# A change to a kernel

A Trainium2 kernel in raw Bass. Each change is traced through the code before it is run; then its result is given, and at the end why.

## The inputs

From the reference program:

~~~python
kernel_name = 'mk_adaln_ffn_d1_seqx_r4_1ecc4f'
~~~

The reference program's inputs, by name, type and shape:

~~~text
x: float32 [8, 256, 1024]
itok_B_2_6: int32 [8]
L0_cond_W_gate: float32 [2752, 1024]
L0_cond_W_up: float32 [2752, 1024]
L0_cond_W_down: float32 [1024, 2752]
L0_cond_A_gate: float32 [1, 16, 16, 1024]
L0_cond_B_gate: float32 [1, 16, 2752, 16]
L0_cond_A_up: float32 [1, 16, 16, 1024]
L0_cond_B_up: float32 [1, 16, 2752, 16]
L0_cond_A_down: float32 [1, 16, 16, 2752]
L0_cond_B_down: float32 [1, 16, 1024, 16]
L0_ffn_W_gate: float32 [1024, 8]
L0_ffn_b_gate: float32 [8]
L0_ffn_W_e: float32 [8, 1024, 1024]
L0_ffn_b_e: float32 [8, 1024]
~~~

## The kernel

This version passes the check below. Parts that the changes do not touch are left out, as marked.

~~~python
from contextlib import ExitStack
import concourse.bass as bass
from concourse import mybir
F32 = mybir.dt.float32
F32R = mybir.dt.float32r
BF16 = mybir.dt.bfloat16
I32 = mybir.dt.int32
U32 = mybir.dt.uint32
ALU = mybir.AluOpType
ACT = mybir.ActivationFunctionType
AX = mybir.AxisListType
T = 2048
H = 1024
F = 2752
NG = 4
NC = 22
NU = 65
S2 = 43
NE = 8
NB = 39
NBP = 40
RW = 3
XAT = [S2 + 4, S2 + 7, S2 + 10, S2 + 13]
class Jobs:
    def __init__(self):
        self.jobs = []
    def add(self, key, fn, *args):
        self.jobs.append((key, len(self.jobs), fn, args))
    def run(self, eng):
        for _, _, fn, args in sorted(self.jobs, key=lambda j: j[:2]):
            fn(eng, *args)
def unit_gate(g, c):
    return g * NU + 2 * c
def unit_up(g, c):
    return g * NU + (2 * c + 1 if c < NC - 1 else 2 * c)
def unit_down(g, h, j):
    return g * NU + S2 + 11 * h + j
def piece_list():
    out = [("x", 0, i) for i in range(4)]
    for g in range(NG):
        for n in range(NU):
            if g + 1 < NG and n in XAT:
                out.append(("x", g + 1, XAT.index(n)))
            out.append(("w", g, n))
    for e in range(NE):
        for k in range(8):
            out.append(("e", e, k))
    return out
def build(nc, xp, xn, wp, agu, bgu, bdn, itok, wgt, bg, we, be, cst_f, cst_i, ident_d, ut_d, out):
    pieces = piece_list()
    at = {p: i for i, p in enumerate(pieces)}
    NW = len(pieces) - 64
    ctx = ExitStack()
    with ctx:
        def sb(name, shape, dt):
            return ctx.enter_context(nc.sbuf_tensor(name, shape, dt))
        def sem(name):
            return ctx.enter_context(nc.semaphore(name))
        XO, AO = 0, 8192
        BO = AO + 21 * 1024 + 512
        LO = BO + 2 * 512
        LA = 38 * 32 + 96
        RN = LO + 2 * LA
        R = sb("R", [128, RN], F32R)
        ring = sb("ring", [128, RW * 2048], F32R)
        TT = sb("TT", [96, 3, 512], F32R)
        raw = sb("raw", [128, RW, 1024], F32)
        braw = sb("braw", [96, 2, 512], F32)
        araw = sb("araw", [128, 2, 608], F32)
        ybuf = sb("ybuf", [128, 4, 1024], F32)
        sbuf2 = sb("sbuf2", [128, 4, 512], F32)
        ytp = sb("ytp", [128, 1024], F32)
        ident = sb("ident", [128, 128], F32)
# ... lines 74 to 76 left out
        wg_s = sb("wg_s", [128, 8, 8], F32)
        bg_s = sb("bg_s", [128, 8], F32)
        Lg = sb("Lg", [128, 16, 8], F32)
# ... lines 80 to 88 left out
        meta = sb("meta", [128, 128], I32)
# ... lines 90 to 92 left out
        PS = ctx.enter_context(nc.psum_tensor("PS", [128, 8, 512], F32))
        def x_t(part, k):
            return R[:, XO + part * 4096 + k * 512: XO + part * 4096 + (k + 1) * 512]
        def act_t(c, part):
            o = AO + c * 1024 + part * 512
            return R[:, o:o + 512]
        def b_t(slot):
            return R[0:96, BO + slot * 512: BO + (slot + 1) * 512]
        def a_t(b):
            return R[:, LO + b * LA: LO + (b + 1) * LA]
        def ring_t(n, part):
            o = (n % RW) * 2048 + part * 1024
            return ring[:, o:o + 1024]
        def s_w_t(e, k, part):
            o = (e % 2) * 16384 + k * 2048 + part * 1024
            return R[:, o:o + 1024]
        s_c = sem("s_c")
        s_cb = sem("s_cb")
        s_init = sem("s_init")
        s_idx = sem("s_idx")
        s_raw = [sem(f"s_raw{i}") for i in range(RW)]
        s_hi, s_lo = sem("s_hi"), sem("s_lo")
        s_pe = sem("s_pe")
# ... lines 116 to 122 left out
        s_ya, s_yd = sem("s_ya"), sem("s_yd")
        s_yst = sem("s_yst")
        s_lt, s_lc, s_lg, s_L = sem("s_lt"), sem("s_lc"), sem("s_lg"), sem("s_L")
# ... lines 126 to 134 left out
        y_d = nc.dram_tensor("y_scratch", (T, H), F32).ap()
# ... lines 136 to 148 left out
        def _(sp):
            def load(i):
                kind, a, b = pieces[i]
                if i >= RW:
                    sp.wait_ge(s_lo, i - RW + 1)
                if kind == "x":
                    src = xp[a * 4 + b]
                elif kind == "w":
                    src = wp[b]
                else:
                    src = we[a, b]
                sp.dma_start(raw[:, i % RW, :], src).then_inc(s_raw[i % RW], 16)
            sp.dma_start(raw[:, 0, :], xp[0]).then_inc(s_raw[0], 16)
            sp.dma_start(lorai[:, :], itok.partition_broadcast(128)).then_inc(s_c, 16)
            sp.dma_start(ci[:, :], cst_i).then_inc(s_c, 16)
            for i in range(1, RW):
                load(i)
            for dst, src in ((ident[:, :], ident_d), (ut[:, :], ut_d), (cf[:, :], cst_f), (wg_s[:, :, :], wgt),
                             (bg_s[:, :], bg.partition_broadcast(128))):
                sp.dma_start(dst, src).then_inc(s_cb, 16)
            for i in range(RW, len(pieces)):
                load(i)
        pool = Jobs()
        def ioa(ap):
            return bass.IndirectOffsetOnAxis(ap=ap, axis=0)
        def gather_a(e, g):
            if g == 0:
                e.wait_ge(s_idx, 3)
            else:
                e.wait_ge(s_ll, 2 * g)
            for b in range(2):
                e.indirect_dma_start(out=araw[:, b, :], out_offset=None, in_=agu,
                                     in_offset=ioa(idx_a[:, 2 * g + b:2 * g + b + 1])).then_inc(s_ar, 16)
        def gather_b(e, g, i):
            n = g * 26 + i
            if n >= 2:
                e.wait_ge(s_bl, n - 1)
            if i < NC:
                for b in range(2):
                    e.indirect_dma_start(out=braw[:, n % 2, b * 256:(b + 1) * 256], out_offset=None, in_=bgu,
                                         in_offset=ioa(idx_b[0:96, 2 * g + b, i:i + 1])).then_inc(s_braw[n % 2], 16)
            else:
                h, b = divmod(i - NC, 2)
                e.indirect_dma_start(out=braw[:, n % 2, :], out_offset=None, in_=bdn,
                                     in_offset=ioa(idx_d[0:96, 2 * g + b, h:h + 1])).then_inc(s_braw[n % 2], 16)
        def braw_value(n):
            return 16 * sum(2 if m % 26 < NC else 1 for m in range(n % 2, n + 1, 2))
        def b_use(g, i):
            if i < NC:
                return unit_up(g, i)
            return unit_down(g, (i - NC) // 2, 10)
        def store_y(e, g):
            e.wait_ge(s_ya, 4 * (g + 1))
            e.wait_ge(s_yd, 4 * (g + 1))
            e.dma_start(y_d[g * 512:(g + 1) * 512, :].rearrange("(t p) n -> p t n", p=128),
                        ybuf[:, :, :]).then_inc(s_yst, 16)
        def copy_x(e, g):
            e.dma_start(out[g * 512:(g + 1) * 512, :], xn[g * 512:(g + 1) * 512, :]).then_inc(s_x0, 16)
            if g == 0:
                e.dma_start(out[T:T + 128, :], xn[0:128, :]).then_inc(s_x0, 16)
        for g in range(NG):
            pool.add(g * NU - 30, gather_a, g)
            for i in range(26):
                n = g * 26 + i
                p2 = n - 2
                pool.add(b_use(p2 // 26, p2 % 26) - 6 if n >= 2 else -20, gather_b, g, i)
            pool.add(g * NU + 10, lambda e, g=g: (e.wait_ge(s_pe, g * NU + 6), copy_x(e, g)))
            pool.add(g * NU + NU - 0.5, store_y, g)
        def gather_y(e, b):
            if b == 0:
                e.wait_ge(s_yst, 16 * NG)
                e.wait_ge(s_pm, 2)
                e.wait_ge(s_x0, 16 * (NG + 1))
                e.wait_ge(s_lt, 16)
            if b >= 3:
                e.wait_ge(s_tp, b - 2)
            e.indirect_dma_start(out=ybuf[:, b % 3, :], out_offset=None, in_=y_d,
                                 in_offset=ioa(gidx[:, b:b + 1])).then_inc(s_gd[b % 3], 16)
        def y_lo(e, b):
            e.wait_ge(s_tc, b + 1)
            e.tensor_tensor(ring_t(b % 2, 1), ytp[:, :], ring_t(b % 2, 0), ALU.subtract).then_inc(s_tlo, 1)
        def scatter(e, b):
            e.wait_ge(s_zr, b + 1)
            if b:
                e.wait_ge(s_sc, 16 * b)
            e.indirect_dma_start(out=out, out_offset=ioa(sidx[:, b:b + 1]),
                                 in_=sbuf2[:, 2 * (b % 2):2 * (b % 2) + 2, :].rearrange("p a n -> p (a n)"),
                                 in_offset=None, compute_op=ALU.add).then_inc(s_sc, 16)
        act = Jobs()
        dve = Jobs()
        def arrived(e, i):
            e.wait_ge(s_raw[i % RW], 16 * (i // RW + 1))
        def piece_dst(i, part):
            kind, a, b = pieces[i]
            if kind == "x":
                o = XO + part * 4096 + b * 1024
                return R[:, o:o + 1024]
            return ring_t(a * NU + b, part)
        def split_hi(e, i):
            kind, a, b = pieces[i]
            arrived(e, i)
            if kind == "w":
                n = a * NU + b
                if n >= RW:
                    e.wait_ge(s_pe, n - RW + 1)
            elif a > 0:
                e.wait_ge(s_pe, (a - 1) * NU + S2)
            e.activation(piece_dst(i, 0), raw[:, i % RW, :], ACT.Copy).then_inc(s_hi, 1)
        def split_lo(e, i):
            e.wait_ge(s_hi, i + 1)
            e.tensor_tensor(piece_dst(i, 1), raw[:, i % RW, :], piece_dst(i, 0), ALU.subtract).then_inc(s_lo, 1)
        for i, (kind, a, b) in enumerate(pieces[:NW]):
            if kind == "w":
                key = a * NU + b - RW
            else:
                key = -5 + i * 0.01 if a == 0 else (a - 1) * NU + XAT[b] - RW - 0.1
            if kind == "w" and a == 0 and b < RW:
                key = -3 + b * 0.1
            act.add(key + 0.5, split_hi, i)
            dve.add(key + 0.55, split_lo, i)
        def grp(ap, off):
            return ap[:, 0:38 * 32].rearrange("p (q m) -> p q m", m=32)[:, :, off:off + 16]
        def a_hi(e, g):
            e.wait_ge(s_ar, 32 * (g + 1))
            e.wait_ge(s_init, 1)
            if g:
                e.wait_ge(s_pe, unit_down(g - 1, 0, 1) + 1)
            for b in range(2):
                e.activation(grp(a_t(b), 0), araw[:, b, :].rearrange("p (q m) -> p q m", m=16),
                             ACT.Copy).then_inc(s_lh, 1)
        def a_lo(e, g):
            for b in range(2):
                e.wait_ge(s_lh, 2 * g + b + 1)
                e.tensor_tensor(grp(a_t(b), 16), araw[:, b, :].rearrange("p (q m) -> p q m", m=16),
                                grp(a_t(b), 0), ALU.subtract).then_inc(s_ll, 1)
        def b_hi(e, n):
            e.wait_ge(s_braw[n % 2], braw_value(n))
            if n >= 2:
                e.wait_ge(s_pe, b_use((n - 2) // 26, (n - 2) % 26) + 1)
            e.activation(b_t(n % 2), braw[:, n % 2, :], ACT.Copy).then_inc(s_bh, 1)
        def b_lo(e, n):
            e.wait_ge(s_bh, n + 1)
            m = b_t(n % 2)[32:64, :]
            e.tensor_tensor(m, braw[32:64, n % 2, :], m, ALU.subtract).then_inc(s_bl, 1)
        def t_hi(e, g):
            e.wait_ge(s_t, 2 * g + 1)
            for q in range(2):
                for r in range(2):
                    e.activation(TT[32 * r:32 * r + 32, q, :], PS[32 * q:32 * q + 32, 2, :], ACT.Copy,
                                 scale=0.5).then_inc(s_th, 1)
        def t_lo(e, g):
            e.wait_ge(s_th, 6 * g + 4)
            for q in range(2):
                e.scalar_tensor_tensor(out=TT[64:96, q, :], in0=PS[32 * q:32 * q + 32, 2, :], scalar=0.5,
                                       in1=TT[0:32, q, :], op0=ALU.mult, op1=ALU.subtract).then_inc(s_tl, 1)
        def td_hi(e, g):
            e.wait_ge(s_t, 2 * g + 2)
            for r in range(2):
                e.activation(TT[32 * r:32 * r + 32, 2, :], PS[0:32, 4, :], ACT.Copy, scale=0.5).then_inc(s_th, 1)
        def td_lo(e, g):
            e.wait_ge(s_th, 6 * g + 6)
            e.scalar_tensor_tensor(out=TT[64:96, 2, :], in0=PS[0:32, 4, :], scalar=0.5, in1=TT[0:32, 2, :],
                                   op0=ALU.mult, op1=ALU.subtract).then_inc(s_tl, 1)
        def silu(e, g, c):
            n = g * NC + c
            e.wait_ge(s_pe, unit_gate(g, c) + 1)
            if n >= 2:
                e.wait_ge(s_a, n - 1)
            bank = 2 * (c % 2)
            if c < NC - 1:
                e.activation(sbuf2[:, c % 2, :], PS[:, bank, :], ACT.Silu).then_inc(s_silu, 1)
            else:
                e.wait_ge(s_act, n)
                e.activation(sbuf2[0:64, c % 2, :], PS[0:64, bank, :], ACT.Silu).then_inc(s_silu, 1)
                e.activation(sbuf2[0:64, 2, :], PS[64:128, bank, :], ACT.Copy).then_inc(s_u21, 1)
        def gated(e, g, c):
            n = g * NC + c
# ... lines 326 to 328 left out
            if c < NC - 1:
                e.wait_ge(s_pe, unit_up(g, c) + 1)
                e.tensor_tensor(sbuf2[:, 2 + c % 2, :], sbuf2[:, c % 2, :], PS[:, 2 * (c % 2) + 1, :],
                                ALU.mult).then_inc(s_a, 1)
            else:
                e.wait_ge(s_u21, g + 1)
                e.tensor_tensor(sbuf2[0:64, 2 + c % 2, :], sbuf2[0:64, c % 2, :], sbuf2[0:64, 2, :],
                                ALU.mult).then_inc(s_a, 1)
        def act_hi(e, g, c):
            n = g * NC + c
            e.wait_ge(s_a, n + 1)
            p = 128 if c < NC - 1 else 64
            e.activation(act_t(c, 0)[0:p, :], sbuf2[0:p, 2 + c % 2, :], ACT.Copy).then_inc(s_ah, 1)
        def act_lo(e, g, c):
            n = g * NC + c
            e.wait_ge(s_ah, n + 1)
            if c < NC - 1:
                dst, p = act_t(c, 1), 128
            else:
                dst, p = act_t(c, 0)[64:128, :], 64
            e.tensor_tensor(dst, sbuf2[0:p, 2 + c % 2, :], act_t(c, 0)[0:p, :], ALU.subtract).then_inc(s_act, 1)
        def y_out(e, g, h, tt, s):
            if tt < 3:
                e.wait_ge(s_z, g * 6 + h * 3 + tt + 1)
            else:
                e.wait_ge(s_pe, unit_down(g, h, 10) + 1)
            if g and h == 0:
                e.wait_ge(s_yst, 16 * g)
                e.wait_ge(s_lt, 4 * g)
            dst = ybuf[:, tt, h * 512:(h + 1) * 512]
            if s is s_ya:
                e.activation(dst, PS[:, 4 * h + tt, :], ACT.Copy).then_inc(s, 1)
            else:
                e.tensor_copy(dst, PS[:, 4 * h + tt, :]).then_inc(s, 1)
        def lt_copy(e, q):
            e.wait_ge(s_lt, q + 1)
            if q:
                e.wait_ge(s_lg, q)
            e.activation(ytp[:, :], PS[:, 5:7, :].rearrange("p a n -> p (a n)"), ACT.Copy).then_inc(s_lc, 1)
        def l_add(e, q):
            e.wait_ge(s_lg, q + 1)
            if q == 0:
                e.wait_ge(s_cb, 80)
            e.tensor_tensor(Lg[:, q, :], PS[:, 7, 0:8], bg_s[:, :], ALU.add).then_inc(s_L, 1)
            e.wait_ge(s_L, 3 * q + 1)
            e.max(mx[:, q, :], Lg[:, q, :]).then_inc(s_L, 1)
            e.wait_ge(s_L, 3 * q + 2)
            e.max_index(mi[:, q, :], mx[:, q, :], Lg[:, q, :]).then_inc(s_L, 1)
        for g in range(NG):
            a_key = -4.9 if g == 0 else unit_down(g - 1, 0, 3)
            act.add(a_key, a_hi, g)
            dve.add(a_key, a_lo, g)
            act.add(g * NU - 0.45, t_hi, g)
            dve.add(g * NU - 0.44, t_lo, g)
            act.add(unit_down(g, 0, 0) + 0.6, td_hi, g)
            dve.add(unit_down(g, 0, 0) + 0.61, td_lo, g)
            for i in range(26):
                n = g * 26 + i
                key = -0.45 + 0.01 * n if n < 2 else b_use((n - 2) // 26, (n - 2) % 26) + 0.7
                act.add(key, b_hi, n)
                dve.add(key + 0.01, b_lo, n)
            for c in range(NC):
                act.add(unit_gate(g, c) + 0.1, silu, g, c)
                dve.add(unit_up(g, c) + 0.2, gated, g, c)
                act.add(unit_up(g, c) + 0.3, act_hi, g, c)
                dve.add(unit_up(g, c) + 0.4, act_lo, g, c)
            for h in range(2):
                for tt in range(4):
                    (dve if tt % 2 else act).add(unit_down(g, h, 10) + 0.2, y_out, g, h, tt, s_yd if tt % 2 else s_ya)
            for tt in range(4):
                q = 4 * g + tt
                key = (g + 1) * NU + 2 * tt + 1 + 0.05
                act.add(key, lt_copy, q)
                dve.add(key + 1, l_add, q)
        bias_raw = araw[:, :, :].rearrange("p b n -> p (b n)")[:, 0:1024]
        bias = R[:, 32768:33792]
        def load_bias(e):
            e.wait_ge(s_ll, 2 * NG)
            e.memset(bias_raw, 0.0).then_inc(s_b0, 1)
            e.wait_ge(s_b0, 1)
            e.dma_start(bias_raw[0:8, :], be).then_inc(s_bd, 16)
            e.dma_start(bias_raw[32:40, :], be).then_inc(s_bd, 16)
        def bias_hi(e):
            e.wait_ge(s_bd, 32)
            e.wait_ge(s_pe, NG * NU)
            e.activation(bias, bias_raw, ACT.Copy).then_inc(s_bias, 1)
        def bias_lo(e):
            e.wait_ge(s_bias, 1)
            e.tensor_tensor(bias[32:64, :], bias_raw[32:64, :], bias[32:64, :], ALU.subtract).then_inc(s_bias, 1)
# ... lines 418 to 420 left out
        def blk_hi(e, b):
            e.wait_ge(s_tp, b + 1)
            if b >= 2:
                e.wait_ge(s_blk, b)
            if b == 0:
                e.wait_ge(s_pm, 2)
                e.wait_ge(s_meta, 1)
            tp = PS[:, 2 * (b % 2):2 * (b % 2) + 2, :].rearrange("p a n -> p (a n)")
            if b:
                e.wait_ge(s_tlo, b)
            e.activation(ytp[:, :], tp, ACT.Copy)
            e.activation(ring_t(b % 2, 0), tp, ACT.Copy).then_inc(s_tc, 1)
        def blk_out(e, b):
            e.wait_ge(s_blk, b + 2)
            if b >= 2:
                e.wait_ge(s_sc, 16 * (b - 1))
            z = PS[:, 4 + 2 * (b % 2):6 + 2 * (b % 2), :]
            e.activation(sbuf2[:, 2 * (b % 2):2 * (b % 2) + 2, :], z, ACT.Relu, scale=0.5).then_inc(s_zr, 1)
# ... lines 439 to 453 left out
        def _(e):
            act.run(e)
            for b in range(NB):
                blk_hi(e, b)
                if b:
                    blk_out(e, b - 1)
            blk_out(e, NB - 1)
        RT = ytp
        OB = ring[:, 0:32 * NBP].rearrange("p (q b) -> p q b", b=NBP)
        OR = ring[:, 32 * NBP:32 * NBP + 4096].rearrange("p (q r) -> p q r", r=128)
        @block.vector
        def _(e):
            n = [0]
            def link(ins):
                n[0] += 1
                ins.then_inc(s_v, 1)
                e.wait_ge(s_v, n[0])
# ... lines 471 to 478 left out
            e.scalar_tensor_tensor(out=idx_d[:, :, :], in0=l3.to_broadcast([128, 8, 2]), scalar=32.0,
                                   in1=cD.rearrange("p (o c) -> p o c", o=1).to_broadcast([128, 8, 2]),
                                   op0=ALU.mult, op1=ALU.add).then_inc(s_idx, 3)
            dve.run(e)
            def bc(ap, shape):
                return ap.to_broadcast(shape)
            idf = RT[:, 0:32].rearrange("p (t s) -> p t s", s=2)
            oh = [RT[:, 32 + 128 * s:160 + 128 * s].rearrange("p (t e) -> p t e", e=8) for s in range(2)]
            e.wait_ge(s_L, 48)
            link(e.tensor_copy(idf, mi[:, :, 0:2]))
            for s in range(2):
# ... lines 490 to 520 left out
            OB4 = OB.rearrange("p (t s) b -> p t (s b)", s=2)
            link(e.tensor_tensor(OB4, OB4, bc(tok1.rearrange("p (t o) -> p t o", o=1), [128, 16, 2 * NBP]), ALU.mult))
            for i in range(4):
                e.tensor_tensor(OR[:, 8 * i:8 * i + 8, :], bc(io128.rearrange("p (o r) -> p o r", o=1), [128, 8, 128]),
                                bc(rf[:, 8 * i:8 * i + 8].rearrange("p (q o) -> p q o", o=1), [128, 8, 128]),
                                ALU.is_equal).then_inc(s_oh, 1)
            eb = RT[:, 672:712]
            cm2 = RT[:, 0:320].rearrange("p (b e) -> p b e", e=8)
            link(e.tensor_tensor(cm2, bc(io40.rearrange("p (b o) -> p b o", o=1), [128, NBP, 8]),
                                 bc(cb.rearrange("p (o e) -> p o e", o=1), [128, NBP, 8]), ALU.is_ge))
            link(e.tensor_reduce(eb, cm2, AX.X, ALU.add))
            link(e.tensor_scalar(eb, eb, 7.0, None, ALU.min))
            link(e.tensor_copy(meta[:, 80:80 + NBP], eb))
            link(e.tensor_scalar(meta[:, 0:NBP], meta[:, 80:80 + NBP], 1, None, ALU.bitwise_and))
            link(e.tensor_scalar(meta[:, NBP:2 * NBP], eb, 8.0, float(NW + 8), ALU.mult, ALU.add))
            link(e.tensor_scalar(meta[:, 120:128], cb, 1.0, None, ALU.add))
            e.tensor_tensor(oE[:, :], eb, ecol.to_broadcast([128, NBP]), ALU.is_equal).then_inc(s_meta, 1)
            e.wait_ge(s_rk, 2)
            pm1, isz = RT[:, 712:752], RT[:, 752:792]
            PM = PS[:, 1, 0:NBP]
            link(e.tensor_scalar(pm1, PM, -1.0, None, ALU.add))
            link(e.tensor_scalar(isz, PM, 0.0, dump, ALU.is_equal, ALU.mult))
            e.tensor_scalar(gidx[:, :], pm1, 0.0, None, ALU.max).then_inc(s_pm, 1)
            e.tensor_tensor(sidx[:, :], pm1, isz, ALU.add).then_inc(s_pm, 1)
            e.wait_ge(s_pe, NG * NU)
            for ex in range(NE):
                if ex >= 2:
                    e.wait_ge(s_blk, e.value_load(meta[0:1, 118 + ex:119 + ex], min_val=1, max_val=NB + 1))
                for k in range(8):
                    i = NW + ex * 8 + k
                    arrived(e, i)
                    link(e.tensor_copy(s_w_t(ex, k, 0), raw[:, i % RW, :]))
                    e.tensor_tensor(s_w_t(ex, k, 1), raw[:, i % RW, :], s_w_t(ex, k, 0), ALU.subtract).then_inc(s_lo, 1)
        @block.tensor
        def _(e):
            def mm3(out_, hi, lo, whi, wlo, start, stop=False):
                e.matmul(out_, hi, whi, start=start, stop=False)
                e.matmul(out_, hi, wlo, start=False, stop=False)
                return e.matmul(out_, lo, whi, start=False, stop=stop)
            def lora_in(g):
                e.wait_ge(s_lo, at[("x", g, 3)] + 1)
                e.wait_ge(s_ll, 2 * g + 2)
                if g:
                    e.wait_ge(s_ya, 4 * g - 2)
                    e.wait_ge(s_yd, 4 * g - 2)
                for b in range(2):
                    for k in range(8):
                        for part in range(2):
                            m = e.matmul(PS[:, 2, b * 256:(b + 1) * 256], a_t(b)[:, k * 64:k * 64 + 128],
                                         x_t(part, k)[:, b * 256:(b + 1) * 256], start=(k == 0 and part == 0),
                                         stop=(k == 7 and part == 1))
                m.then_inc(s_t, 1)
            def lora_out(g, c, bank, q, last):
                n = g * 26 + c
                e.wait_ge(s_bl, n + 1)
                e.wait_ge(s_tl, 3 * g + 2)
                for b in range(2):
                    o = b * 256 + q * 128
                    m = e.matmul(PS[:, bank, b * 256:(b + 1) * 256], b_t(n % 2)[:, o:o + 128],
                                 TT[:, q, b * 256:(b + 1) * 256], start=False, stop=last and b == 1)
                return m
            def first(g, c, q):
                n = g * NU + 2 * c + q
                bank = 2 * (c % 2) + q
                m0 = g * NC + c
                e.wait_ge(s_lo, at[("w", g, 2 * c + q)] + 1)
                if m0 >= 2:
                    if q == 0:
                        e.wait_ge(s_silu, m0 - 1)
                    else:
                        e.wait_ge(s_a, m0 - 1)
                if c % 2 == 0 and g:
                    e.wait_ge(s_u21, g)
                w = [ring_t(n, 0), ring_t(n, 1)]
                for k in range(8):
                    sl = slice(k * 128, (k + 1) * 128)
                    e.matmul(PS[:, bank, :], w[0][:, sl], x_t(0, k), start=(k == 0), stop=False)
                    e.matmul(PS[:, bank, :], w[0][:, sl], x_t(1, k), start=False, stop=False)
                    e.matmul(PS[:, bank, :], w[1][:, sl], x_t(0, k), start=False, stop=False)
                if c == NC - 1:
                    lora_out(g, c, bank, 0, False)
                    lora_out(g, c, bank, 1, True).then_inc(s_pe, 1)
                else:
                    lora_out(g, c, bank, q, True).then_inc(s_pe, 1)
            def lora_down_in(g, c):
                e.wait_ge(s_act, g * NC + c + 1)
                if c == 0 and g:
                    e.wait_ge(s_ya, 4 * g)
                for part in range(2 if c < NC - 1 else 1):
                    for b in range(2):
                        m = e.matmul(PS[:, 4, b * 256:(b + 1) * 256], a_t(b)[:, (16 + c) * 32:(16 + c) * 32 + 128],
                                     act_t(c, part)[:, b * 256:(b + 1) * 256],
                                     start=(c == 0 and part == 0 and b == 0), stop=(c == NC - 1),
                                     skip_group_check=True)
                if c == NC - 1:
                    m.then_inc(s_t, 1)
            def down(g, h, j):
                n = unit_down(g, h, j)
                e.wait_ge(s_lo, at[("w", g, n - g * NU)] + 1)
                e.wait_ge(s_act, g * NC + 2 * j + 2 if h == 0 else g * NC + NC)
                if j == 0 and h == 0:
                    e.wait_ge(s_a, g * NC + NC - 1)
                    e.wait_ge(s_u21, g + 1)
                if j == 0 and h == 1:
                    e.wait_ge(s_tl, 3 * g + 3)
                    if g:
                        e.wait_ge(s_lc, 4 * g)
                        e.wait_ge(s_L, 12 * g)
                w = [ring_t(n, 0), ring_t(n, 1)]
                def part(tt, cc):
                    c = 2 * j + cc
                    o = PS[:, 4 * h + tt, :]
                    ts = slice(tt * 128, (tt + 1) * 128)
                    whi, wlo = (x[:, cc * 512:(cc + 1) * 512] for x in w)
                    if c < NC - 1:
                        return mm3(o, act_t(c, 0)[:, ts], act_t(c, 1)[:, ts], whi, wlo, start=(c == 0))
                    e.matmul(o, act_t(c, 0)[:, ts], whi, start=False, stop=False)
                    return e.matmul(o, act_t(c, 0)[:, ts], wlo, start=False, stop=False)
                if j < 10:
                    for cc in range(2):
                        for tt in range(4):
                            m = part(tt, cc)
                    m.then_inc(s_pe, 1)
                    return
                e.wait_ge(s_tl, 3 * g + 3)
                e.wait_ge(s_bl, g * 26 + NC + 2 * h + 2)
                for tt in range(4):
                    part(tt, 0)
                    part(tt, 1)
                    nb_ = g * 26 + NC + 2 * h + tt // 2
                    e.matmul(PS[:, 4 * h + tt, :], TT[:, 2, tt * 128:(tt + 1) * 128], b_t(nb_ % 2),
                             start=False, stop=True).then_inc(s_z if tt < 3 else s_pe, 1)
            def logit_turn(q):
                g = q // 4
                if q % 4 == 0:
                    e.wait_ge(s_ya, 4 * (g + 1))
                    e.wait_ge(s_yd, 4 * (g + 1))
                if q == 0:
                    e.wait_ge(s_cb, 80)
                if q:
                    e.wait_ge(s_lc, q)
                for k in range(8):
                    m = e.transpose(PS[:, 5 + k // 4, (k % 4) * 128:(k % 4 + 1) * 128],
                                    ybuf[:, q % 4, k * 128:(k + 1) * 128], ident[:, :])
                m.then_inc(s_lt, 1)
            def logit_sum(q):
                e.wait_ge(s_lc, q + 1)
                if q:
                    e.wait_ge(s_L, 3 * q - 2)
                for k in range(8):
                    m = e.matmul(PS[:, 7, 0:8], ytp[:, k * 128:(k + 1) * 128], wg_s[:, k, :],
                                 start=(k == 0), stop=(k == 7))
                m.then_inc(s_lg, 1)
            for g in range(NG):
                lora_in(g)
                for c in range(NC):
                    first(g, c, 0)
                    if g and 1 <= c <= 4:
                        logit_turn(4 * (g - 1) + c - 1)
                    if c:
                        lora_down_in(g, c - 1)
                    if c < NC - 1:
                        first(g, c, 1)
                    if g and 1 <= c <= 4:
                        logit_sum(4 * (g - 1) + c - 1)
                for h in range(2):
                    for j in range(11):
                        down(g, h, j)
                        if h == 0 and j == 0:
                            lora_down_in(g, NC - 1)
            for tt in range(4):
                logit_turn(4 * (NG - 1) + tt)
                logit_sum(4 * (NG - 1) + tt)
            e.wait_ge(s_m, 1)
            rk = PS[:, 0, 0:136].rearrange("p (t e) -> p t e", e=8)
            for t in range(16):
                n_ = 16 - t
                e.matmul(rk[:, t + 1:17, :], ut[:, 128:256],
                         msk[:, t:t + 1, :].to_broadcast([128, n_, 8]), start=(t == 0), stop=False,
                         skip_group_check=True)
            e.matmul(rk[:, 0:16, :], ut[:, 0:128], msk[:, :, :], start=False, stop=True,
                     skip_group_check=True).then_inc(s_rk, 1)
            for q in range(32):
                if q % 8 == 0:
# ... lines 705 to 707 left out
            def turn(b):
                e.wait_ge(s_gd[b % 3], 16 * (b // 3 + 1))
                if b >= 2:
                    e.wait_ge(s_tc, b - 1)
                for k in range(8):
                    m = e.transpose(PS[:, 2 * (b % 2) + k // 4, (k % 4) * 128:(k % 4 + 1) * 128],
                                    ybuf[:, b % 3, k * 128:(k + 1) * 128], ident[:, :])
                    if b == 0 and k == 0:
                        m.then_inc(s_blk, 1)
                m.then_inc(s_tp, 1)
            e.wait_ge(s_meta, 1)
            turn(0)
            e.wait_ge(s_bias, 2)
            for b in range(NB):
                if b + 1 < NB:
                    turn(b + 1)
                side = e.value_load(meta[0:1, b:b + 1], min_val=0, max_val=1)
                ready = e.value_load(meta[0:1, NBP + b:NBP + b + 1], min_val=NW + 8, max_val=NW + 64)
                off = e.snap(side * 16384)
                e.wait_ge(s_tc, b + 1)
                e.wait_ge(s_tlo, b + 1)
                e.wait_ge(s_lo, ready)
                if b >= 2:
                    e.wait_ge(s_zr, b - 1)
# ... lines 732 to 760 left out
def kernel(**inputs):
# ... lines 762 to 766 left out
    A = {k: np.asarray(v) for k, v in inputs.items()}
    x = A["x"].reshape(T, H)
    xp = x.reshape(4, 512, 4, 2, 128).transpose(0, 2, 4, 3, 1).reshape(16, 128, 1024)
    def first(w):
        n = w.shape[0] // 128
        return w.reshape(n, 128, 8, 128).transpose(0, 3, 2, 1).reshape(n, 128, 1024)
    wg, wu, wd = A["L0_cond_W_gate"], A["L0_cond_W_up"], A["L0_cond_W_down"]
    g21, u21 = first(wg[:2688]), first(wu[:2688])
    both = first(np.concatenate([wg[2688:], wu[2688:]], 0))
# ... lines 776 to 792 left out
    cf, ci, ident, ut = tables()
# ... lines 794 to 800 left out
    args = [nc.dram_tensor(f"in_{k}", v.shape, mb.dt.from_np(v.dtype), kind="ExternalInput").ap()
            for k, v in arrays.items()]
    out = nc.dram_tensor("out_0", (T + 128, H), mb.dt.float32, kind="ExternalOutput").ap()
# ... lines 804 to 807 left out
~~~

## The check

Each version is built for the chip and then run in the instruction-level simulator with its race detector on. The run must end, and the outputs must be finite and agree with the reference within bounds. A version can fail by a data race, a semaphore race, a deadlock, NaN or inf, wrong values, a read of memory that it has not written, or a refusal by the build. The simulator fills memory that was never written with NaN and refuses most reads of bytes that still belong to an earlier tile.

## Change 1, to the kernel above

~~~diff
--- before.py
+++ after.py
@@ -21,6 +21,8 @@
 NBP = 40
 RW = 3
 XAT = [S2 + 4, S2 + 7, S2 + 10, S2 + 13]
+EARLY = {(0, 0): S2 + 3, (0, 1): S2 + 5, (0, 2): S2 + 7, (0, 3): S2 + 9, (0, 4): S2 + 15, (0, 5): S2 + 16,
+         (0, 6): S2 + 17, (0, 7): S2 + 18, (1, 0): S2 + 19, (1, 1): S2 + 20, (1, 2): S2 + 21}
 class Jobs:
     def __init__(self):
         self.jobs = []
@@ -36,20 +38,27 @@
 def unit_down(g, h, j):
     return g * NU + S2 + 11 * h + j
 def piece_list():
-    out = [("x", 0, i) for i in range(4)]
+    out = [("w", 0, 0)] + [("x", 0, i) for i in range(4)]
     for g in range(NG):
         for n in range(NU):
             if g + 1 < NG and n in XAT:
                 out.append(("x", g + 1, XAT.index(n)))
-            out.append(("w", g, n))
+            if g == NG - 1:
+                out += [("e", e, k) for e, k in EARLY if EARLY[e, k] == n]
+            if (g, n) != (0, 0):
+                out.append(("w", g, n))
     for e in range(NE):
         for k in range(8):
-            out.append(("e", e, k))
+            if (e, k) not in EARLY:
+                out.append(("e", e, k))
     return out
 def build(nc, xp, xn, wp, agu, bgu, bdn, itok, wgt, bg, we, be, cst_f, cst_i, ident_d, ut_d, out):
     pieces = piece_list()
     at = {p: i for i, p in enumerate(pieces)}
-    NW = len(pieces) - 64
+    LT = [(q, h, h) for q in range(12) for h in range(2)]
+    LT += [(12 + t, 0, t % 2) for t in range(4)] + [(12 + t, 1, t % 2) for t in range(4)]
+    LT_AT = {(q, h): m for m, (q, h, _) in enumerate(LT)}
+    NP = len(pieces)
     ctx = ExitStack()
     with ctx:
         def sb(name, shape, dt):
@@ -158,11 +167,11 @@
                 else:
                     src = we[a, b]
                 sp.dma_start(raw[:, i % RW, :], src).then_inc(s_raw[i % RW], 16)
-            sp.dma_start(raw[:, 0, :], xp[0]).then_inc(s_raw[0], 16)
+            load(0)
+            load(1)
             sp.dma_start(lorai[:, :], itok.partition_broadcast(128)).then_inc(s_c, 16)
             sp.dma_start(ci[:, :], cst_i).then_inc(s_c, 16)
-            for i in range(1, RW):
-                load(i)
+            load(2)
             for dst, src in ((ident[:, :], ident_d), (ut[:, :], ut_d), (cf[:, :], cst_f), (wg_s[:, :, :], wgt),
                              (bg_s[:, :], bg.partition_broadcast(128))):
                 sp.dma_start(dst, src).then_inc(s_cb, 16)
@@ -219,7 +228,7 @@
                 e.wait_ge(s_yst, 16 * NG)
                 e.wait_ge(s_pm, 2)
                 e.wait_ge(s_x0, 16 * (NG + 1))
-                e.wait_ge(s_lt, 16)
+                e.wait_ge(s_lt, 32)
             if b >= 3:
                 e.wait_ge(s_tp, b - 2)
             e.indirect_dma_start(out=ybuf[:, b % 3, :], out_offset=None, in_=y_d,
@@ -243,7 +252,12 @@
             if kind == "x":
                 o = XO + part * 4096 + b * 1024
                 return R[:, o:o + 1024]
+            if kind == "e":
+                return s_w_t(a, b, part)
             return ring_t(a * NU + b, part)
+        def early_after(e, k):
+            j = 8 * e + k - 4
+            return unit_down(NG - 1, 1, j) if j >= 0 else unit_up(NG - 1, NC - 1)
         def split_hi(e, i):
             kind, a, b = pieces[i]
             arrived(e, i)
@@ -251,19 +265,23 @@
                 n = a * NU + b
                 if n >= RW:
                     e.wait_ge(s_pe, n - RW + 1)
+            elif kind == "e":
+                e.wait_ge(s_pe, early_after(a, b) + 1)
             elif a > 0:
                 e.wait_ge(s_pe, (a - 1) * NU + S2)
             e.activation(piece_dst(i, 0), raw[:, i % RW, :], ACT.Copy).then_inc(s_hi, 1)
         def split_lo(e, i):
             e.wait_ge(s_hi, i + 1)
             e.tensor_tensor(piece_dst(i, 1), raw[:, i % RW, :], piece_dst(i, 0), ALU.subtract).then_inc(s_lo, 1)
-        for i, (kind, a, b) in enumerate(pieces[:NW]):
+        for i, (kind, a, b) in enumerate(pieces):
             if kind == "w":
-                key = a * NU + b - RW
+                key = a * NU + b - RW if (a, b) != (0, 0) else -7
+            elif kind == "x":
+                key = -6 + i * 0.01 if a == 0 else (a - 1) * NU + XAT[b] - RW - 0.1
+            elif (a, b) in EARLY:
+                key = (NG - 1) * NU + EARLY[a, b] - RW - 0.1
             else:
-                key = -5 + i * 0.01 if a == 0 else (a - 1) * NU + XAT[b] - RW - 0.1
-            if kind == "w" and a == 0 and b < RW:
-                key = -3 + b * 0.1
+                break
             act.add(key + 0.5, split_hi, i)
             dve.add(key + 0.55, split_lo, i)
         def grp(ap, off):
@@ -354,32 +372,36 @@
                 e.wait_ge(s_pe, unit_down(g, h, 10) + 1)
             if g and h == 0:
                 e.wait_ge(s_yst, 16 * g)
-                e.wait_ge(s_lt, 4 * g)
+                e.wait_ge(s_lt, 8 * g)
             dst = ybuf[:, tt, h * 512:(h + 1) * 512]
             if s is s_ya:
                 e.activation(dst, PS[:, 4 * h + tt, :], ACT.Copy).then_inc(s, 1)
             else:
                 e.tensor_copy(dst, PS[:, 4 * h + tt, :]).then_inc(s, 1)
-        def lt_copy(e, q):
-            e.wait_ge(s_lt, q + 1)
-            if q:
-                e.wait_ge(s_lg, q)
-            e.activation(ytp[:, :], PS[:, 5:7, :].rearrange("p a n -> p (a n)"), ACT.Copy).then_inc(s_lc, 1)
+        def lt_banks(q):
+            return ((5, 6), 7) if q < 12 else ((0, 1), 2 + q % 4 // 2)
+        def lt_copy(e, m):
+            q, h, slot = LT[m]
+            e.wait_ge(s_lt, m + 1)
+            if m >= 2:
+                e.wait_ge(s_lg, m - 1)
+            e.activation(ytp[:, slot * 512:(slot + 1) * 512], PS[:, lt_banks(q)[0][slot], :], ACT.Copy).then_inc(s_lc, 1)
         def l_add(e, q):
-            e.wait_ge(s_lg, q + 1)
+            e.wait_ge(s_lg, LT_AT[q if q < 12 else q | 1, 1] + 1)
             if q == 0:
                 e.wait_ge(s_cb, 80)
-            e.tensor_tensor(Lg[:, q, :], PS[:, 7, 0:8], bg_s[:, :], ALU.add).then_inc(s_L, 1)
+            col = 8 * (q % 4)
+            e.tensor_tensor(Lg[:, q, :], PS[:, lt_banks(q)[1], col:col + 8], bg_s[:, :], ALU.add).then_inc(s_L, 1)
             e.wait_ge(s_L, 3 * q + 1)
             e.max(mx[:, q, :], Lg[:, q, :]).then_inc(s_L, 1)
             e.wait_ge(s_L, 3 * q + 2)
             e.max_index(mi[:, q, :], mx[:, q, :], Lg[:, q, :]).then_inc(s_L, 1)
         for g in range(NG):
-            a_key = -4.9 if g == 0 else unit_down(g - 1, 0, 3)
+            a_key = -4.0 if g == 0 else unit_down(g - 1, 0, 3)
             act.add(a_key, a_hi, g)
             dve.add(a_key, a_lo, g)
-            act.add(g * NU - 0.45, t_hi, g)
-            dve.add(g * NU - 0.44, t_lo, g)
+            act.add(g * NU - 0.25, t_hi, g)
+            dve.add(g * NU - 0.24, t_lo, g)
             act.add(unit_down(g, 0, 0) + 0.6, td_hi, g)
             dve.add(unit_down(g, 0, 0) + 0.61, td_lo, g)
             for i in range(26):
@@ -397,9 +419,14 @@
                     (dve if tt % 2 else act).add(unit_down(g, h, 10) + 0.2, y_out, g, h, tt, s_yd if tt % 2 else s_ya)
             for tt in range(4):
                 q = 4 * g + tt
-                key = (g + 1) * NU + 2 * tt + 1 + 0.05
-                act.add(key, lt_copy, q)
-                dve.add(key + 1, l_add, q)
+                if g < NG - 1:
+                    for h in range(2):
+                        act.add(unit_gate(g + 1, tt + 1) + 0.06, lt_copy, LT_AT[q, h])
+                    dve.add(unit_up(g + 1, tt + 1) + 0.06, l_add, q)
+                else:
+                    act.add(unit_down(g, 1, tt + 1) + 0.06, lt_copy, LT_AT[q, 0])
+                    act.add(unit_down(g, 1, 10) + 0.2, lt_copy, LT_AT[q, 1])
+                    dve.add(unit_down(g, 1, 10) + 0.3, l_add, q)
         bias_raw = araw[:, :, :].rearrange("p b n -> p (b n)")[:, 0:1024]
         bias = R[:, 32768:33792]
         def load_bias(e):
@@ -532,7 +559,7 @@
             link(e.tensor_scalar(eb, eb, 7.0, None, ALU.min))
             link(e.tensor_copy(meta[:, 80:80 + NBP], eb))
             link(e.tensor_scalar(meta[:, 0:NBP], meta[:, 80:80 + NBP], 1, None, ALU.bitwise_and))
-            link(e.tensor_scalar(meta[:, NBP:2 * NBP], eb, 8.0, float(NW + 8), ALU.mult, ALU.add))
+            link(e.tensor_scalar(meta[:, NBP:2 * NBP], eb, 8.0, float(NP - 56), ALU.mult, ALU.add))
             link(e.tensor_scalar(meta[:, 120:128], cb, 1.0, None, ALU.add))
             e.tensor_tensor(oE[:, :], eb, ecol.to_broadcast([128, NBP]), ALU.is_equal).then_inc(s_meta, 1)
             e.wait_ge(s_rk, 2)
@@ -542,12 +569,13 @@
             link(e.tensor_scalar(isz, PM, 0.0, dump, ALU.is_equal, ALU.mult))
             e.tensor_scalar(gidx[:, :], pm1, 0.0, None, ALU.max).then_inc(s_pm, 1)
             e.tensor_tensor(sidx[:, :], pm1, isz, ALU.add).then_inc(s_pm, 1)
-            e.wait_ge(s_pe, NG * NU)
-            for ex in range(NE):
+            for ex in range(1, NE):
                 if ex >= 2:
                     e.wait_ge(s_blk, e.value_load(meta[0:1, 118 + ex:119 + ex], min_val=1, max_val=NB + 1))
                 for k in range(8):
-                    i = NW + ex * 8 + k
+                    if (ex, k) in EARLY:
+                        continue
+                    i = at[("e", ex, k)]
                     arrived(e, i)
                     link(e.tensor_copy(s_w_t(ex, k, 0), raw[:, i % RW, :]))
                     e.tensor_tensor(s_w_t(ex, k, 1), raw[:, i % RW, :], s_w_t(ex, k, 0), ALU.subtract).then_inc(s_lo, 1)
@@ -558,11 +586,7 @@
                 e.matmul(out_, hi, wlo, start=False, stop=False)
                 return e.matmul(out_, lo, whi, start=False, stop=stop)
             def lora_in(g):
-                e.wait_ge(s_lo, at[("x", g, 3)] + 1)
                 e.wait_ge(s_ll, 2 * g + 2)
-                if g:
-                    e.wait_ge(s_ya, 4 * g - 2)
-                    e.wait_ge(s_yd, 4 * g - 2)
                 for b in range(2):
                     for k in range(8):
                         for part in range(2):
@@ -591,15 +615,26 @@
                         e.wait_ge(s_a, m0 - 1)
                 if c % 2 == 0 and g:
                     e.wait_ge(s_u21, g)
+                if c == 0 and g:
+                    e.wait_ge(s_ya, 4 * g - 2)
+                    e.wait_ge(s_yd, 4 * g - 2)
                 w = [ring_t(n, 0), ring_t(n, 1)]
                 for k in range(8):
                     sl = slice(k * 128, (k + 1) * 128)
+                    if c == 0 and q == 0 and k % 2 == 0:
+                        e.wait_ge(s_lo, at[("x", g, k // 2)] + 1)
                     e.matmul(PS[:, bank, :], w[0][:, sl], x_t(0, k), start=(k == 0), stop=False)
                     e.matmul(PS[:, bank, :], w[0][:, sl], x_t(1, k), start=False, stop=False)
                     e.matmul(PS[:, bank, :], w[1][:, sl], x_t(0, k), start=False, stop=False)
                 if c == NC - 1:
                     lora_out(g, c, bank, 0, False)
                     lora_out(g, c, bank, 1, True).then_inc(s_pe, 1)
+                elif c == 0:
+                    if q == 0:
+                        lora_in(g)
+                    else:
+                        lora_out(g, 0, 0, 0, True).then_inc(s_pe, 1)
+                        lora_out(g, 0, 1, 1, True).then_inc(s_pe, 1)
                 else:
                     lora_out(g, c, bank, q, True).then_inc(s_pe, 1)
             def lora_down_in(g, c):
@@ -624,7 +659,7 @@
                 if j == 0 and h == 1:
                     e.wait_ge(s_tl, 3 * g + 3)
                     if g:
-                        e.wait_ge(s_lc, 4 * g)
+                        e.wait_ge(s_lc, 8 * g)
                         e.wait_ge(s_L, 12 * g)
                 w = [ring_t(n, 0), ring_t(n, 1)]
                 def part(tt, cc):
@@ -645,52 +680,73 @@
                 e.wait_ge(s_tl, 3 * g + 3)
                 e.wait_ge(s_bl, g * 26 + NC + 2 * h + 2)
                 for tt in range(4):
+                    if g == NG - 1 and h == 1:
+                        if tt >= 2:
+                            logit_turn(LT_AT[10 + tt, 1])
+                        if tt >= 3:
+                            logit_sum(LT_AT[9 + tt, 1])
                     part(tt, 0)
                     part(tt, 1)
                     nb_ = g * 26 + NC + 2 * h + tt // 2
                     e.matmul(PS[:, 4 * h + tt, :], TT[:, 2, tt * 128:(tt + 1) * 128], b_t(nb_ % 2),
                              start=False, stop=True).then_inc(s_z if tt < 3 else s_pe, 1)
-            def logit_turn(q):
-                g = q // 4
-                if q % 4 == 0:
+            def logit_turn(m):
+                q, h, slot = LT[m]
+                g, tt = q // 4, q % 4
+                if m == 0:
+                    e.wait_ge(s_cb, 80)
+                if m >= 2:
+                    e.wait_ge(s_lc, m - 1)
+                if g < NG - 1:
                     e.wait_ge(s_ya, 4 * (g + 1))
                     e.wait_ge(s_yd, 4 * (g + 1))
-                if q == 0:
-                    e.wait_ge(s_cb, 80)
-                if q:
-                    e.wait_ge(s_lc, q)
-                for k in range(8):
-                    m = e.transpose(PS[:, 5 + k // 4, (k % 4) * 128:(k % 4 + 1) * 128],
-                                    ybuf[:, q % 4, k * 128:(k + 1) * 128], ident[:, :])
-                m.then_inc(s_lt, 1)
-            def logit_sum(q):
-                e.wait_ge(s_lc, q + 1)
-                if q:
+                else:
+                    e.wait_ge(s_yd if tt % 2 else s_ya, 4 * g + 2 * h + tt // 2 + 1)
+                for k in range(4):
+                    i = e.transpose(PS[:, lt_banks(q)[0][slot], k * 128:(k + 1) * 128],
+                                    ybuf[:, tt, h * 512 + k * 128:h * 512 + (k + 1) * 128], ident[:, :])
+                i.then_inc(s_lt, 1)
+            def logit_sum(m):
+                q, h, slot = LT[m]
+                e.wait_ge(s_lc, m + 1)
+                if q and h == 0 and q <= 12:
                     e.wait_ge(s_L, 3 * q - 2)
-                for k in range(8):
-                    m = e.matmul(PS[:, 7, 0:8], ytp[:, k * 128:(k + 1) * 128], wg_s[:, k, :],
-                                 start=(k == 0), stop=(k == 7))
-                m.then_inc(s_lg, 1)
+                col = 8 * (q % 4)
+                for k in range(4):
+                    i = e.matmul(PS[:, lt_banks(q)[1], col:col + 8],
+                                 ytp[:, slot * 512 + k * 128:slot * 512 + (k + 1) * 128], wg_s[:, 4 * h + k, :],
+                                 start=(k == 0 and h == 0 and (q < 12 or q % 2 == 0)), stop=(k == 3 and h == 1),
+                                 skip_group_check=True)
+                i.then_inc(s_lg, 1)
             for g in range(NG):
-                lora_in(g)
                 for c in range(NC):
                     first(g, c, 0)
                     if g and 1 <= c <= 4:
-                        logit_turn(4 * (g - 1) + c - 1)
+                        for h in range(2):
+                            logit_turn(LT_AT[4 * (g - 1) + c - 1, h])
                     if c:
                         lora_down_in(g, c - 1)
                     if c < NC - 1:
                         first(g, c, 1)
                     if g and 1 <= c <= 4:
-                        logit_sum(4 * (g - 1) + c - 1)
+                        for h in range(2):
+                            logit_sum(LT_AT[4 * (g - 1) + c - 1, h])
                 for h in range(2):
                     for j in range(11):
                         down(g, h, j)
                         if h == 0 and j == 0:
                             lora_down_in(g, NC - 1)
-            for tt in range(4):
-                logit_turn(4 * (NG - 1) + tt)
-                logit_sum(4 * (NG - 1) + tt)
+                        if g == NG - 1 and h == 1:
+                            if 1 <= j <= 4:
+                                logit_turn(LT_AT[11 + j, 0])
+                            if 2 <= j <= 5:
+                                logit_sum(LT_AT[10 + j, 0])
+            last = [LT_AT[12 + t, 1] for t in range(4)]
+            logit_turn(last[2])
+            logit_sum(last[1])
+            logit_turn(last[3])
+            logit_sum(last[2])
+            logit_sum(last[3])
             e.wait_ge(s_m, 1)
             rk = PS[:, 0, 0:136].rearrange("p (t e) -> p t e", e=8)
             for t in range(16):
@@ -722,7 +778,7 @@
                 if b + 1 < NB:
                     turn(b + 1)
                 side = e.value_load(meta[0:1, b:b + 1], min_val=0, max_val=1)
-                ready = e.value_load(meta[0:1, NBP + b:NBP + b + 1], min_val=NW + 8, max_val=NW + 64)
+                ready = e.value_load(meta[0:1, NBP + b:NBP + b + 1], min_val=NP - 56, max_val=NP)
                 off = e.snap(side * 16384)
                 e.wait_ge(s_tc, b + 1)
                 e.wait_ge(s_tlo, b + 1)
~~~

### Trace

1. Hunks in order.
- EARLY: 11 expert pieces with unit positions. `piece_list`: `("w",0,0)` comes first and early pieces are placed in g=3. NW gives way to NP; LT and LT_AT list 32 half-row logit steps.
- SP: `load(0)`, `load(1)`, `load(2)` around the lorai and ci loads.
- `gather_y` waits `s_lt` 32. `piece_dst`, `early_after` and `split_hi` handle kind "e"; split keys are redone.
- `y_out` waits `8*g`. `lt_copy` and `l_add` work on half steps (ytp halves; banks 5, 6, 7 or 0, 1, 2, 3). The keys of a_hi and t_hi move.
- DVE: meta ready base, a dropped `wait_ge(s_pe, NG * NU)`, early pieces skipped.
- PE: `lora_in` sits inside `first`; both c=0 `s_pe` increments come after q=1. Logit turns and sums are interleaved into `down`. The bounds of `ready` change.

2. Does split order still equal piece order, as the `s_hi` and `s_lo` counts require? Split_hi keys: w(0,0) -6.5; x(0,0..3) -5.49 to -5.46; w(0,1) -1.5; w(0,2) -0.5; w(0,3) 0.5. Pieces are indices 0, 1-4, 5, 6, 7. In g=3, early (0,0) precedes w46 at 195+43.4 against 43.5, and follows w45 at 42.5. The orders agree through (1,2), then w64, then `break`. The DVE keys add 0.05 and keep that order.

3. Start-up. SP loads 0, 1, 2 with no wait; load(3) needs `s_lo` 1, given by w(0,0), the first split. PE `first(0,0,0)` waits `s_lo` 1, then 2, 3, 4, 5 at k=0, 2, 4, 6. These match `at[("x",0,k//2)]+1`, so x is complete before `lora_in`, which lost its own x wait.

4. Does delaying the first `s_pe` increment stall ACT? It needs w(g,1) (key 65g-1.5), `s_tl` (t_hi 65g-0.25) and `s_bl` (b_hi -0.45 for g=0, 65g-0.3 later). The first ACT jobs needing the increment are silu at 65g+0.1 and w(g,3) at 65g+0.5. w(g,2) at 65g-0.5 waits only 65g. All producers precede the consumers.

5. Bank 0 now stays open while `lora_in` writes bank 2 and q=1 writes bank 1. A start clears only its own bank's bits, so the late `lora_out` into banks 0 and 1 still accumulates. For g≥1 the moved `s_ya`/`s_yd >= 4*g-2` waits stand before the first bank 0 write, covering the four h=0 evacuations. `first(g,1,0)` reuses bank 2 only after `lora_out` has waited `s_tl 3g+2`, which follows t_hi through `s_th`.

6. Early destinations. `s_w_t(0,0..3)` covers R columns 0-8191, exactly x. It waits `unit_up(3,21)+1` = 195+43, and every `first` and `lora_in(3)` is behind that count. k=4 covers 8192-10239, act c=0,1, last read by `down(3,1,0)`; j=0 gives that unit. (1,0) begins at 16384 = act c=8, j=4 → c=8,9. (1,2) is c=12,13, j=6. DVE's low half waits `s_hi`, so it inherits the order.

7. Can an early split block a weight that PE needs? (0,0) sits at 43.4 needing unit 42; (0,4) at 55.4 needing unit 54, whose weight was split at 51.5; (0,7) at 58.4 needs unit 57 (weight at 54.5); (1,2) at 61.4 needs unit 60. Each needed unit's weight is earlier in the ACT order, so no cycle arises here.

8. Logit steps for q<12. Slot is m%2 throughout. Turn m waits `s_lc m-1`, so copy m-2 of the same bank is done. Copy m waits `s_lg m-1`, so sum m-2, reader of the same ytp half, is done. At c=1 PE issues first, turns 2q and 2q+1, the up unit, then sums; both copies are at gate+0.06 and need only the previous c's sums. `l_add` at up+0.06 waits LT_AT[q,1]+1, both halves. The next q's h=0 sum waits `s_L 3q-2`, so DVE is out of bank 7.

9. Tail turns. Turn 24 (q=12) follows `down(3,1,1)`, waits `s_ya` 13 and writes bank 0, evacuated by tt=0. Turn 25 waits `s_yd` 13 for bank 1. Sum 24 writes bank 2: has tt=2 been copied out? Sum 24 waits `s_lc` 25; that copy is at ACT key 55.06, behind `y_out` tt=2 at 53.2. The Trainium skill's PSUM page says ScalarE's queue is strict FIFO. A queue order alone is issue order, so a second check is useful: the printed `blk_hi` puts `s_tc` only on its second activation while `y_lo` reads the first one's ytp, the same reliance on in-order completion within ACT. Sum 26 into bank 3 follows turn 27, which waits `s_yd` 14, i.e. tt=3.

10. Written bits in banks 2 and 3. Sum 24 starts and clears bank 2; q=13's h=0 sum has no start and finds its columns 8-15 clear, so it overwrites; h=1 adds. The PSUM page of the Trainium skill states that a start clears the whole bank and that writes without it overwrite where clear. q=14 starts bank 3 likewise. `l_add` for q=12 waits LT_AT[13,1]+1 = 30, after all bank 2 sums; q=14 and 15 wait 32. Matmul and DVE therefore do not meet in a bank.

11. Does the end deadlock? ACT at 64.2 runs y_out 0, y_out 2, then copies 28 to 31, by insertion order. In `down(3,1,10)` tt=2: turn 28 needs `s_lc` 27 and `s_ya` 15 (tt=0's `s_z`). tt=3: turn 29 needs `s_lc` 28 and `s_yd` 15; sum 28 needs copy 28, which follows y_out 2, whose `s_z` is already issued. Then turn 30 (`s_lc` 29, `s_ya` 16), sum 29 (copy 29 needs `s_lg` 28), turn 31 (`s_yd` 16 after the final `s_pe`), sum 30, sum 31 (copy 31 needs `s_lg` 30). Every wait is met.

12. The dropped DVE wait. `e.wait_ge(s_L, 48)` remains; it implies `s_lg` 32, and sum 31 is PE work after every `down`, so act, ring and ytp are free. ybuf: `y_out` for group g waits 8g turns and `gather_y` waits 32, matching eight per group.

13. Ready counts: NP = 16+260+64 = 340, base 284. (0,7) has 60 pieces behind it, count 280 ≤ 284. (1,7) has 48 behind, count 292 = 284+8. Expert 7 gives 340, the upper bound. DVE handles (1,3) onward in piece order.

14. gated, kernel and tables are partly left out; no printed change needs the hidden lines to move. The riskiest new access is sum 24's write of bank 2, closed by `e.wait_ge(s_lc, m + 1)` behind `y_out` on ACT; next is early weight over act, closed by `e.wait_ge(s_pe, early_after(a, b) + 1)`. No fault was found, so the forecast is a pass.

Verdict before the run: it passes the check (chance of passing: 87 in 100).

### Result

The version passed the check.

## Why change 1 passed

A near version failed with a data race:

~~~text
PsumBankConflict: PSUM bank conflict (core 0): DVE READ(PS) and the earlier PE WRITE(PS) both use PSUM bank 3, partitions 0-31, and nothing orders them: the earlier instruction is PE instruction #7308 and engine DVE is only synchronized with PE instructions through #7300.
Prior Instruction I-14381 :  PE Matmult out=[dt.float32@PS_set+1544:[[4096, 128], [1, 8]]] in=[dt.float32@wg_s_set+56:[[64, 128], [1, 8]], dt.float32@ytp_set+896:[[1024, 128], [1, 128]]] start_tensor_calc=False stop_tensor_calc=True tile_size=(128, 128) tile_position=(0, 0)  update:S[s_lg]++1
[cut]
~~~

From that version to this one:

~~~diff
--- before.py
+++ after.py
@@ -380,5 +380,5 @@
                 e.tensor_copy(dst, PS[:, 4 * h + tt, :]).then_inc(s, 1)
         def lt_banks(q):
-            return ((5, 6), 7) if q < 12 else ((0, 1), 3)
+            return ((5, 6), 7) if q < 12 else ((0, 1), 2 + q % 4 // 2)
         def lt_copy(e, m):
             q, h, slot = LT[m]
@@ -388,5 +388,5 @@
             e.activation(ytp[:, slot * 512:(slot + 1) * 512], PS[:, lt_banks(q)[0][slot], :], ACT.Copy).then_inc(s_lc, 1)
         def l_add(e, q):
-            e.wait_ge(s_lg, LT_AT[q, 1] + 1)
+            e.wait_ge(s_lg, LT_AT[q if q < 12 else q | 1, 1] + 1)
             if q == 0:
                 e.wait_ge(s_cb, 80)
@@ -716,5 +716,5 @@
                     i = e.matmul(PS[:, lt_banks(q)[1], col:col + 8],
                                  ytp[:, slot * 512 + k * 128:slot * 512 + (k + 1) * 128], wg_s[:, 4 * h + k, :],
-                                 start=(k == 0 and h == 0 and q <= 12), stop=(k == 3 and h == 1),
+                                 start=(k == 0 and h == 0 and (q < 12 or q % 2 == 0)), stop=(k == 3 and h == 1),
                                  skip_group_check=True)
                 i.then_inc(s_lg, 1)
~~~

The tail is the easiest place to break. Four logit rows share few banks, and their second halves, steps 28 to 31, finish one at a time while DVE is already collecting results.

In the near version all four rows used bank 3, and `l_add` waited only `LT_AT[q, 1] + 1`, which is 29 for q=12. The named write is at 1544 = 3*512 + 8 with `wg_s` offset 56, so it is the last matmul of step 29 (q=13, second half). The reader is likely `l_add` of q=12. Instruction #7300 is likely the last `down` matmul, reached by `y_out` through `s_pe`; the four transposes of step 30 and four matmuls of step 29 lead to #7308.

This version puts q=12, 13 in bank 2 and q=14, 15 in bank 3, and waits on `q | 1`: 30 for the first pair, 32 for the second. DVE therefore reads a bank only after every sum into it. Both edits are needed: without the longer wait, step 29 meets the read in bank 2; without the split, steps 30 and 31 meet it in bank 3. The `q % 2 == 0` start opens each new bank.

The deciding rule is the Trainium skill's PSUM page: two engines on one bank and quadrant collide even at disjoint columns. The message agrees. A chip run is not run.

The trace in hindsight. Step 10 decided it: it recounted `LT_AT[13,1]+1 = 30` and 32 for the second pair, which is the protection that the near version lacked. Step 9 found the evacuation of bank 2 ordered by ScalarE's strict FIFO, then leaned on the passing `blk_hi` as precedent, which is support rather than proof; the pass settles it for the checker only. The end order in step 11 and the ready counts in step 13 (280 against 284, 292, 340) also recount correctly, and the run ending bears them out. No step rested on left-out lines.

To carry over. When several partial sums are packed into one PSUM bank, check that the reader on another engine waits for every write to the whole bank that does not itself wait for the reader, not only for the columns that it reads.
